# A change to a kernel

A Trainium2 kernel in Tile for eight cores. Each change is traced through the code before it is run; then its result is given, and at the end why.

## The inputs

From the reference program:

~~~python
kernel_name = 'mk_macaron_d1_jaxref_r4_499d14'
~~~

The reference program's inputs, by name, type and shape, before any split over the cores:

~~~text
L0_attn_x: bfloat16 [16, 512, 256]
L0_attn_norm_w: bfloat16 [256]
L0_attn_norm_b: bfloat16 [256]
L0_attn_Win: bfloat16 [256, 1024]
L0_attn_conv_w: bfloat16 [512, 1, 4]
L0_attn_conv_b: bfloat16 [512]
L0_attn_dt_w: bfloat16 [512, 512]
L0_attn_dt_b: bfloat16 [512]
L0_attn_A_log: bfloat16 [512, 64]
L0_attn_D: bfloat16 [512]
L0_attn_Bp: bfloat16 [512, 64]
L0_attn_Cp: bfloat16 [512, 64]
L0_attn_Wout: bfloat16 [512, 256]
L0_ffn_kernel: bfloat16 [256, 256]
L0_ffn_bias: bfloat16 [256]
L0_ffn_a: bfloat16 [256, 16]
L0_ffn_b: bfloat16 [16, 256]
~~~

## The kernel

This version passes the check below.

~~~python
from contextlib import ExitStack
from concourse import bass, mybir
from concourse.replica_groups import get_cc_xor_peer_info
BF = mybir.dt.bfloat16
F32 = mybir.dt.float32
I32 = mybir.dt.int32
ALU = mybir.AluOpType
AF = mybir.ActivationFunctionType
ET = mybir.EngineType
AX = mybir.AxisListType
P = 128
NB = 2
T = 512
NT = NB * T
DM = 256
DI = 512
NS = 64
NJ = 8
TB = 32
NBLK = T // TB
NQ = TB // 8
SL = 512 // TB
SB = 16
QS = TB // SB
NU = NS * 8 // (SL * QS)
LEAD = SB + 2
PIECES = (154, 154, 154)
OFFS = (0, 154, 308, 462)
PL = 462
NP = DI - PL
XG = 8
EPS = 1e-5
MAGIC = 12582912.0
SEND = tuple((j,) for j in range(NJ))
HALF = (slice(0, 64), slice(64, 128))
def input_shard_spec():
    return {"L0_attn_x": (("core_a", "core_b", "hbm"), None, None)}
def kernel(tc, ins, outs):
    nc = tc.nc
    V, S, G, PE = nc.vector, nc.scalar, nc.gpsimd, nc.tensor
    x = ins["L0_attn_x"]
    w = {k[len("L0_attn_"):] if k.startswith("L0_attn_") else k[len("L0_"):]: v for k, v in ins.items()}
    out = outs[0]
    with ExitStack() as top:
        cp = top.enter_context(tc.sbuf_pool(name="const", bufs=1))
        ident = cp.tile([P, P], BF, name="ident")
        id64 = cp.tile([P, 64], BF, name="id64")
        perm = cp.tile([P, P], BF, name="perm")
        mask16 = cp.tile([P, SL], BF, name="mask16")
        negh = cp.tile([P, NJ], F32, name="negh")
        V.memset(negh[:], -0.5)
        ones = cp.tile([1, P], BF, name="ones")
        weff = cp.tile([P, 2, DM], BF, name="weff")
        hbias = cp.tile([1, DM], BF, name="hbias")
        wout = cp.tile([P, 4, DM], BF, name="wout")
        x1 = cp.tile([P, NJ, DM], F32, name="x1")
        winz = [cp.tile([P, 2, DI], BF, name=f"winz{i}") for i in range(2)]
        dgD = cp.tile([P, 4, P], BF, name="dgD")
        xnT = [cp.tile([P, 2, 4, P], BF, name=f"xnT{jh}") for jh in range(2)]
        hT = [t[:].rearrange("p k j c -> p k (j c)") for t in xnT]
        hTs = [cp.tile([P, 2, 512], BF, name=f"hTs{jh}") for jh in range(2)]
        szT = cp.tile([P, 4, NT], BF, name="szT")
        xsDT = cp.tile([P, 4, NT], BF, name="xsDT")
        ut1 = cp.tile([P, 4, DI], BF, name="ut1")
        uT1 = cp.tile([P, 4, 512], BF, name="uT1")
        uts = [cp.tile([P, DI], BF, name=f"u{j}")[:] for j in range(4)] + [ut1[:, j, :] for j in range(4)]
        bct = cp.tile([P, NJ, 2 * NS], BF, name="bct")
        cb = cp.tile([P, NJ], F32, name="cb")
        ct = cp.tile([P, T], BF, name="ct")
        dtS = cp.tile([P, 8, T], BF, name="dtS")
        aw = cp.tile([P, 8, NQ, NS], BF, name="aw")
        cw = [cp.tile([P, 32, 64], BF, name=f"cw{h}") for h in range(2)]
        def diag_from(dst, n, base, cm, step):
            G.affine_select(out=dst, in_=dst, compare_op=ALU.not_equal, fill=1.0, base=base,
                            pattern=[[step, n]], channel_multiplier=cm)
        work = ExitStack()
        ep = work.enter_context(tc.sbuf_pool(name="decay", bufs=3))
        ddr = [cp.tile([P, 8, SL, TB], BF, name=f"dd{i}") for i in range(2)]
        bp = work.enter_context(tc.sbuf_pool(name="bwin", bufs=3))
        hbm = top.enter_context(tc.tile_pool(name="hbm", bufs=1, space=bass.MemoryType.DRAM))
        bwd = [hbm.tile([P, 32, 64], BF, name=f"bwd{h}") for h in range(2)]
        xsp = work.enter_context(tc.sbuf_pool(name="xs", bufs=3))
        hpool = cp.tile([P, NP], F32, name="hpool")
        cbp = work.enter_context(tc.sbuf_pool(name="cbd", bufs=2))
        bwin, dds, es, ys, cbds, xss = {}, {}, {}, {}, {}, {}
        def prep_half(hb, eng):
            j, hh = divmod(hb, 2)
            bw = bp.tile([P, 32, 64], BF, name="bw")
            eng.tensor_tensor(bw[:], id64[:, hh * 32:hh * 32 + 32].unsqueeze(2).to_broadcast([P, 32, 64]),
                              bct[:, j, 0:NS].unsqueeze(1).to_broadcast([P, 32, 64]), ALU.mult)
            bwin[hb] = bw
        def load_half(hb):
            j, hh = divmod(hb, 2)
            d = bwd[hh][:]
            for b in range(NB):
                p0 = 64 * b + 32 * hh
                dst = bass.AP(d.tensor, d.offset + p0 * 2048, [[2048 + 64, 32], [1, 64]])
                nc.sync.dma_start(out=dst, in_=bct[p0:p0 + 32, j, 0:NS])
            bw = bp.tile([P, 32, 64], BF, name="bw")
            nc.sync.dma_start(out=bw[:], in_=d)
            bwin[hb] = bw
        def load_dd(k):
            dd = ddr[k % 2]
            for c in range(SL):
                nc.sync.dma_start(out=dd[c::SL, :, c, :], in_=dtS[c::SL, :, k * TB:(k + 1) * TB])
            dds[k] = dd
        def prep_cw(hb, eng):
            hh = hb % 2
            flat = cw[hh][:].rearrange("p a b -> p (a b)")
            dst = bass.AP(flat.tensor, flat.offset + 32 * hh, [list(flat.ap[0]), [65, 32]])
            if eng is S:
                S.activation(dst, ct[:, hb * 32:hb * 32 + 32], AF.Copy)
            else:
                eng.tensor_copy(dst, ct[:, hb * 32:hb * 32 + 32])
        def prep_cb(j, eng):
            c = cbp.tile([P, 64], BF, name="cbd")
            if eng is S:
                S.activation(c[:], id64[:], AF.Copy, scale=cb[:, j:j + 1])
            else:
                eng.tensor_scalar(c[:], id64[:], cb[:, j:j + 1], None, ALU.mult)
            cbds[j] = c
        def prep_dd(k, eng, mask):
            dd = ddr[k % 2]
            for e in range(8):
                eng.tensor_tensor(dd[:, e], mask, dtS[:, e, k * TB:(k + 1) * TB].unsqueeze(1).to_broadcast([P, SL, TB]), ALU.mult)
            dds[k] = dd
        with work:
            ap = work.enter_context(tc.psum_pool(name="a", bufs=2))
            def decay_unit(u, pool=None, touch=None):
                n, i = divmod(u, NU)
                k, o = divmod(n * SB, TB)
                if i == 0:
                    es[n] = ep.tile([P, SB, DI], BF, name="E")
                e, q = divmod(i * QS, NQ)
                a = (ap if pool is None else pool).tile([P, 512], F32, name="a" if pool is None else "pm")
                if touch is not None:
                    kt, c = touch
                    PE.matmul(a[HALF[0], 0:16], lhsT=aw[HALF[1], 0, 0, :], rhs=dds[kt][HALF[1], 0, c, 0:16],
                              start=True, stop=True, skip_group_check=True)
                for qi in range(QS):
                    for s in range(2):
                        PE.matmul(a[HALF[s], qi * SL * SB:(qi + 1) * SL * SB], lhsT=aw[HALF[1 - s], e, q + qi, :],
                                  rhs=dds[k][HALF[1 - s], e, :, o:o + SB], start=True, stop=True, skip_group_check=True)
                d0 = e * 64 + q * SL
                S.activation(es[n][:, :, d0:d0 + SL * QS].rearrange("p t d -> p d t"),
                             a[:].rearrange("p (d t) -> p d t", t=SB), AF.Exp)
            with ExitStack() as pre:
                pp = pre.enter_context(tc.sbuf_pool(name="pre", bufs=1))
                psT = pre.enter_context(tc.psum_pool(name="psT", bufs=2))
                psM = pre.enter_context(tc.psum_pool(name="psM", bufs=4))
                xa = [pp.tile([P, 4, DM], BF, name=f"xa{jh}") for jh in range(2)]
                def load_x(jh):
                    for b in range(NB):
                        nc.sync.dma_start(out=xa[jh][HALF[b]],
                                          in_=x[b, jh * 256:(jh + 1) * 256].rearrange("(j t) m -> t j m", t=64))
                kw = pp.tile([P, 2, DM], BF, name="kw")
                S.dma_start(out=kw[:], in_=w["ffn_kernel"][:, :].rearrange("(k p) f -> p k f", p=P))
                load_x(0)
                la = pp.tile([P, 2, 16], BF, name="la")
                S.dma_start(out=la[:], in_=w["ffn_a"][:, :].rearrange("(k p) f -> p k f", p=P))
                lb = pp.tile([16, DM], BF, name="lb")
                S.dma_start(out=lb[:], in_=w["ffn_b"][:, :])
                bias_raw = pp.tile([1, DM], BF, name="bias_raw")
                S.dma_start(out=bias_raw[:], in_=w["ffn_bias"][:].unsqueeze(0))
                win = pp.tile([P, 2, DI], BF, name="win")
                winr = w["Win"][:, :].rearrange("(k p) f -> p k f", p=P)
                nc.sync.dma_start(out=win[:], in_=winr[:, :, 0:DI])
                load_x(1)
                al = pp.tile([P, 8, NS], BF, name="al")
                for h in range(2):
                    S.dma_start(out=al[HALF[h]], in_=w["A_log"][:, :].rearrange("(k p) f -> p k f", p=64))
                vr = pp.tile([16, P], BF, name="vr")
                for i, nm in enumerate(("conv_b", "dt_b", "D")):
                    nc.sync.dma_start(out=vr[4 * i:4 * i + 4, :], in_=w[nm][:].rearrange("(k p) -> k p", p=P))
                nc.sync.dma_start(out=vr[12:14, :], in_=w["norm_w"][:].rearrange("(k p) -> k p", p=P))
                nc.sync.dma_start(out=vr[14:16, :], in_=w["norm_b"][:].rearrange("(k p) -> k p", p=P))
                cvr = pp.tile([4, P * 4], BF, name="cvr")
                nc.sync.dma_start(out=cvr[:], in_=w["conv_w"][:, 0, :].rearrange("(k p) f -> k (p f)", p=P))
                dtw = pp.tile([P, 4, DI], BF, name="dtw")
                nc.sync.dma_start(out=dtw[:], in_=w["dt_w"][:, :].rearrange("(k p) f -> p k f", p=P))
                bcw = pp.tile([P, 4, 2 * NS], BF, name="bcw")
                nc.sync.dma_start(out=bcw[:, :, 0:NS], in_=w["Bp"][:, :].rearrange("(k p) f -> p k f", p=P))
                nc.sync.dma_start(out=bcw[:, :, NS:2 * NS], in_=w["Cp"][:, :].rearrange("(k p) f -> p k f", p=P))
                for i in range(2):
                    for h in range(2):
                        nc.sync.dma_start(out=winz[i][HALF[h]], in_=winr[HALF[h ^ i], :, DI:2 * DI])
                nc.sync.dma_start(out=wout[:], in_=w["Wout"][:, :].rearrange("(k p) f -> p k f", p=P))
                vv = pp.tile([P, 32], F32, name="vv")
                am = pp.tile([P, 1], F32, name="am")
                amb = pp.tile([P, 1], BF, name="amb")
                g1 = pp.tile([1, 1], F32, name="g1")
                g1b = pp.tile([1, 1], BF, name="g1b")
                laT = pp.tile([16, 2, P], BF, name="laT")
                sc = pp.tile([P, 8], F32, name="sc")
                mx, s0, shi, slo, inv, nh, nl, rr = (sc[:, i:i + 1] for i in range(8))
                qc = pp.tile([P, 2 * DM], F32, name="qc")
                qd = pp.tile([P, 2 * DM], F32, name="qd")
                mq = pp.tile([P, NQ], F32, name="mq")
                mfull = pp.tile([P, SL, TB], BF, name="mfull")
                warm = pp.tile([P, 1], F32, name="warm")
                st = pp.tile([P, NJ, 6], F32, name="st")
                mv = pp.tile([P, NJ, 2], F32, name="mv")
                rs = pp.tile([P, NJ], F32, name="rs")
                xn = [pp.tile([P, 4, DM], BF, name=f"xn{jh}") for jh in range(2)]
                st2 = pp.tile([P, NJ, 6], F32, name="st2")
                mv2 = pp.tile([P, NJ, 2], F32, name="mv2")
                rs2 = pp.tile([P, NJ], F32, name="rs2")
                dg = pp.tile([P, 4, 4, P], BF, name="dg")
                xp = [pp.tile([P, 4, NB, 259], BF, name=f"xp{jh}") for jh in range(2)]
                xsT = xsDT
                dtT = [pp.tile([P, 4, 512], BF, name=f"dtT{jh}") for jh in range(2)]
                af = dtT[1][:].rearrange("p d t -> p (d t)")[:, 0:1024].bitcast(F32).rearrange("p (k s) -> p k s", k=8)
                bcp = qc[:].rearrange("p (j s) -> p j s", j=NJ)
                kwf = kw[:].rearrange("p k f -> p (k f)")
                def tok(jh):
                    return slice(jh * 512, (jh + 1) * 512)
                def split_b(ap):
                    return ap.rearrange("p (j b t) -> p j b t", b=NB, t=64)
                def ln1_stats(jh, jjs):
                    for jj in jjs:
                        j = jh * 4 + jj
                        V.bn_stats(st[:, j, :], xa[jh][:, jj, :])
                        V.bn_aggr(mv[:, j, :], st[:, j, :])
                def ln1_rs(jh):
                    r = slice(jh * 4, jh * 4 + 4)
                    V.tensor_scalar(rs[:, r], mv[:, r, 1], EPS, None, ALU.add)
                    G.tensor_tensor(rs[:, r], rs[:, r], negh[:, r], ALU.pow)
                def ln1_apply(jh):
                    pt = psT.tile([P, 1024], BF, name="pt")
                    for jj in range(4):
                        j = jh * 4 + jj
                        V.tensor_scalar(xn[jh][:, jj, :], xa[jh][:, jj, :], mv[:, j, 0:1], rs[:, j:j + 1], ALU.subtract, ALU.mult)
                        for k in range(2):
                            PE.transpose(pt[:, (k * 4 + jj) * P:(k * 4 + jj + 1) * P], xn[jh][:, jj, k * P:(k + 1) * P], ident[:])
                    S.activation(xnT[jh][:], pt[:].rearrange("p (k j c) -> p k j c", k=2, j=4), AF.Copy)
                def split(hi, lo, src):
                    V.tensor_single_scalar(hi.bitcast(I32), src.bitcast(I32), -4096, ALU.bitwise_and)
                    V.tensor_sub(lo, src, hi)
                def ffn1(jh, jp):
                    pm = psM.tile([P, 512], F32, name="pm")
                    for i in range(2):
                        jj = jp * 2 + i
                        o = pm[:, i * DM:(i + 1) * DM]
                        PE.matmul(o, lhsT=ident[:], rhs=xa[jh][:, jj, :], start=True, stop=False)
                        PE.matmul(o, lhsT=ones[:], rhs=hbias[:], start=False, stop=False)
                        for k in range(2):
                            PE.matmul(o, lhsT=xnT[jh][:, k, jj, :], rhs=weff[:, k, :], start=False, stop=(k == 1))
                    j = jh * 4 + jp * 2
                    S.activation(x1[:, j:j + 2, :], pm[:].rearrange("p (j f) -> p j f", j=2), AF.Copy)
                    return pm
                def ln2_stats(jh, jp, pm):
                    j0 = jh * 4 + jp * 2
                    for j in range(j0, j0 + 2):
                        V.bn_stats(st2[:, j, :], pm[:, (j - j0) * DM:(j - j0 + 1) * DM])
                    for j in range(j0, j0 + 2):
                        V.bn_aggr(mv2[:, j, :], st2[:, j, :])
                    r = slice(j0, j0 + 2)
                    V.tensor_scalar(rs2[:, r], mv2[:, r, 1], 1.0 + EPS, EPS * EPS, ALU.mult, ALU.add)
                    G.tensor_tensor(rs2[:, r], rs2[:, r], negh[:, r], ALU.pow)
                pts = {}
                def ln2_apply(jh):
                    pt = psT.tile([P, 1024], BF, name="pt")
                    for jj in range(4):
                        j = jh * 4 + jj
                        V.tensor_scalar(xn[jh][:, jj, :], x1[:, j, :], mv2[:, j, 0:1], rs2[:, j:j + 1], ALU.subtract, ALU.mult)
                        for k in range(2):
                            PE.transpose(pt[:, (k * 4 + jj) * P:(k * 4 + jj + 1) * P], xn[jh][:, jj, k * P:(k + 1) * P], ident[:])
                    pts[jh] = pt
                def ln2_close(jh):
                    pt = pts[jh]
                    S.activation(hT[jh][:, 0, :], pt[:, 0:512], AF.Identity, scale=vv[:, 12:13], bias=vv[:, 14:15])
                    V.tensor_scalar(hT[jh][:, 1, :], pt[:, 512:1024], vv[:, 13:14], vv[:, 15:16], ALU.mult, ALU.add)
                def inproj(jh):
                    for d in range(4):
                        pm = psM.tile([P, 512], F32, name="pm")
                        for k in range(2):
                            PE.matmul(pm[:], lhsT=win[:, k, d * P:(d + 1) * P], rhs=hT[jh][:, k, :], start=(k == 0), stop=(k == 1))
                        dst = xp[jh][:, d, :, 3:259].rearrange("p b (j t) -> p j b t", t=64)
                        if d % 2 == 0:
                            V.tensor_copy(dst, split_b(pm[:]))
                        else:
                            S.activation(dst, split_b(pm[:]), AF.Copy)
                    if jh == 0:
                        G.tensor_copy(xp[1][:, :, :, 0:3], xp[0][:, :, :, 256:259])
                def conv(jh, ds):
                    for d in ds:
                        pm = psM.tile([P, 512], F32, name="pm")
                        for k in range(4):
                            PE.matmul(pm[:], lhsT=dg[:, d, k, :],
                                      rhs=xp[jh][:, d, :, k:k + 256].rearrange("p b (j t) -> p j b t", t=64),
                                      start=(k == 0), stop=(k == 3))
                        S.activation(xsT[:, d, tok(jh)], pm[:], AF.Silu, bias=vv[:, d:d + 1])
                def dtproj(jh):
                    for d in range(4):
                        pm = psM.tile([P, 512], F32, name="pm")
                        for k in range(4):
                            PE.matmul(pm[:], lhsT=dtw[:, k, d * P:(d + 1) * P], rhs=xsT[:, k, tok(jh)], start=(k == 0), stop=(k == 3))
                        S.activation(dtT[jh][:, d, :], pm[:], AF.Softplus, bias=vv[:, 4 + d:5 + d])
                def dt_by_state(jh, eng):
                    for b in range(NB):
                        for g in range(2):
                            eng.tensor_copy(dtS[HALF[1 - b], g::2, jh * 256:(jh + 1) * 256].rearrange("p d (j t) -> p d j t", t=64),
                                            dtT[jh][HALF[g], :, :].rearrange("p d (j b t) -> p d j b t", b=NB, t=64)[:, :, :, b, :])
                uv = [dtT[0][:].rearrange("p d (h c) -> p d h c", h=2), uT1[:].rearrange("p d (h c) -> p d h c", h=2)]
                def make_u(jh, eng):
                    eng.tensor_tensor(uv[jh], dtT[jh][:].rearrange("p d (h c) -> p d h c", h=2),
                                      xsT[:, :, tok(jh)].rearrange("p d (h c) -> p d h c", h=2), ALU.mult)
                def u_by_token(jh, jj):
                    pt = psT.tile([P, 1024], BF, name="pt")
                    for d in range(4):
                        PE.transpose(pt[:, d * P:(d + 1) * P], uv[jh][:, d, jj // 2, (jj % 2) * P:(jj % 2 + 1) * P], ident[:])
                    V.tensor_copy(uts[jh * 4 + jj], pt[:, 0:DI])
                def make_bc(jh):
                    pm = psM.tile([P, 512], F32, name="pm")
                    for jj in range(4):
                        j = jh * 4 + jj
                        for k in range(4):
                            PE.matmul(pm[:, jj * P:(jj + 1) * P], lhsT=xsT[:, k, j * P:(j + 1) * P], rhs=bcw[:, k, :],
                                      start=(k == 0), stop=(k == 3))
                    V.tensor_copy(bct[:, jh * 4:jh * 4 + 4, :], pm[:].rearrange("p (j f) -> p j f", j=4))
                def make_ct(jh):
                    pm = psM.tile([P, 512], F32, name="pm")
                    for b in range(NB):
                        for k in range(4):
                            PE.matmul(pm[HALF[b], 0:256], lhsT=bcw[:, k, NS:2 * NS], rhs=split_b(xsT[:, k, tok(jh)])[:, :, b, :],
                                      start=(k == 0), stop=(k == 3))
                    V.tensor_copy(ct[:, jh * 256:(jh + 1) * 256], pm[:, 0:256])
                def make_cb(jh):
                    js = slice(jh * 4, jh * 4 + 4)
                    G.tensor_tensor(bcp[:, js], bct[:, js, 0:NS], bct[:, js, NS:2 * NS], ALU.mult)
                    n = NS // 2
                    while n >= 1:
                        o = bcp[:, js, 0:n] if n > 1 else cb[:, js].unsqueeze(2)
                        G.tensor_tensor(o, bcp[:, js, 0:n], bcp[:, js, n:2 * n], ALU.add)
                        n //= 2
                def filler(n):
                    pm = psM.tile([P, 512], F32, name="pm")
                    for _ in range(n):
                        PE.matmul(pm[:], lhsT=ident[:], rhs=win[:, 0, 0:512], start=True, stop=True)
                with tc.manual_schedule(engines={ET.PE, ET.DVE, ET.Activation, ET.Pool}):
                    V.memset(ones[:], 1.0)
                    V.memset(xp[0][:, :, :, 0:3], 0.0)
                    V.memset(warm[:], 0.0)
                    G.memset(ident[:], 0.0)
                    diag_from(ident[:], P, 0, 1, -1)
                    G.memset(id64[:], 0.0)
                    diag_from(id64[:], 64, 0, 1, -1)
                    diag_from(id64[:], 64, -64, 1, -1)
                    V.tensor_reduce(out=am[:], in_=kwf, axis=AX.X, op=ALU.max, apply_absolute_value=True)
                    V.tensor_copy(amb[:], am[:])
                    pt = psT.tile([P, 1024], BF, name="pt")
                    PE.transpose(pt[0:1, 0:P], amb[:], ident[:])
                    ln1_stats(0, (0, 1))
                    V.reduce_max(out=g1[:], in_=pt[0:1, 0:P], axis=AX.X)
                    V.tensor_copy(g1b[:], g1[:])
                    pm = psM.tile([P, 512], F32, name="pm")
                    PE.matmul(pm[:, 0:1], lhsT=ones[:], rhs=g1b[:], start=True, stop=True)
                    ln1_stats(0, (2, 3))
                    ln1_rs(0)
                    pt = psT.tile([P, 1024], BF, name="pt")
                    for k in range(2):
                        PE.transpose(pt[0:16, k * P:(k + 1) * P], la[:, k, :], ident[:])
                    S.activation(laT[:], pt[0:16, 0:2 * P].rearrange("p (k f) -> p k f", k=2), AF.Copy, scale=0.5)
                    pl = psM.tile([P, 512], F32, name="pm")
                    for k in range(2):
                        PE.matmul(pl[:, k * DM:(k + 1) * DM], lhsT=laT[:, k, :], rhs=lb[:], start=True, stop=True)
                    V.tensor_copy(mx, pm[:, 0:1])
                    V.tensor_scalar(s0, mx, 1.0 / 7.0, None, ALU.mult)
                    split(shi, slo, s0)
                    V.scalar_tensor_tensor(rr, shi, -7.0, mx, ALU.mult, ALU.add)
                    V.scalar_tensor_tensor(rr, slo, -7.0, rr, ALU.mult, ALU.add)
                    V.scalar_tensor_tensor(s0, rr, 1.0 / 7.0, s0, ALU.mult, ALU.add)
                    V.reciprocal(inv, s0)
                    V.tensor_scalar(qc[:], kwf, inv, -0.5, ALU.mult, ALU.add)
                    ln1_apply(0)
                    split(shi, slo, s0)
                    V.tensor_scalar(nh, shi, -1.0, None, ALU.mult)
                    V.tensor_scalar(nl, slo, -1.0, None, ALU.mult)
                    V.tensor_scalar(rr, s0, 0.5, None, ALU.mult)
                    V.tensor_scalar(qc[:], qc[:], MAGIC, MAGIC, ALU.add, ALU.subtract)
                    V.tensor_scalar(qc[:], qc[:], 0.5, None, ALU.add)
                    V.scalar_tensor_tensor(qd[:], qc[:], nh, kwf, ALU.mult, ALU.add)
                    V.scalar_tensor_tensor(qd[:], qc[:], nl, qd[:], ALU.mult, ALU.add)
                    V.scalar_tensor_tensor(qd[:], qd[:], inv, qc[:], ALU.mult, ALU.add)
                    V.tensor_scalar(qd[:], qd[:], MAGIC, MAGIC, ALU.add, ALU.subtract)
                    V.tensor_scalar(qd[:], qd[:], -8.0, 7.0, ALU.max, ALU.min)
                    V.scalar_tensor_tensor(weff[:].rearrange("p k f -> p (k f)"), qd[:], rr, pl[:], ALU.mult, ALU.add)
                    pt = psT.tile([P, 1024], BF, name="pt")
                    PE.transpose(pt[:, 0:16], vr[:], ident[0:16, 0:16])
                    for f in range(4):
                        PE.transpose(pt[:, 16 + 4 * f:20 + 4 * f], cvr[:].rearrange("k (p f) -> k p f", f=4)[:, :, f], ident[0:4, 0:4])
                    S.activation(hbias[:], bias_raw[:], AF.Copy, scale=0.5)
                    S.activation(vv[:], pt[:, 0:32], AF.Copy)
                    S.activation(af, al[:], AF.Exp)
                    S.activation(warm[:], warm[:], AF.Silu)
                    def taps(d):
                        for k in range(4):
                            S.activation(dg[:, d, k, :], ident[:], AF.Copy, scale=vv[:, 16 + 4 * k + d:17 + 4 * k + d])
                    taps(0)
                    taps(1)
                    G.memset(ddr[1][:], 0.0)
                    for h in range(2):
                        nc.sync.dma_start(out=bwd[h][:], in_=ddr[1][:].rearrange("p e c t -> p (e c t)")[:, 0:2048].rearrange("p (a b) -> p a b", b=64))
                    G.memset(perm[:], 0.0)
                    diag_from(perm[:], P, -64, 1, -1)
                    diag_from(perm[:], P, 64, 1, -1)
                    filler(9)
                    pma = ffn1(0, 0)
                    pmb = ffn1(0, 1)
                    taps(2)
                    taps(3)
                    for d in range(4):
                        S.activation(dgD[:, d, :], ident[:], AF.Copy, scale=vv[:, 8 + d:9 + d])
                    filler(4)
                    ln1_stats(1, (0, 1, 2, 3))
                    ln2_stats(0, 0, pma)
                    ln2_stats(0, 1, pmb)
                    ln1_rs(1)
                    ln2_apply(0)
                    ln1_apply(1)
                    ln2_close(0)
                    filler(3)
                    inproj(0)
                    pma = ffn1(1, 0)
                    pmb = ffn1(1, 1)
                    ln2_stats(1, 0, pma)
                    ln2_stats(1, 1, pmb)
                    conv(0, (0, 1, 2))
                    ln2_apply(1)
                    ln2_close(1)
                    conv(0, (3,))
                    inproj(1)
                    for h in range(2):
                        G.memset(cw[h][:], 0.0)
                    V.tensor_add(mask16[:], id64[:, 0:16], id64[:, 16:32])
                    for q in range(2, 4):
                        V.tensor_add(mask16[:], mask16[:], id64[:, q * 16:(q + 1) * 16])
                    G.tensor_copy(mfull[:], mask16[:].unsqueeze(2).to_broadcast([P, SL, TB]))
                    V.tensor_reduce(out=mq[:], in_=id64[:].rearrange("p (q r) -> p q r", r=SL), axis=AX.X, op=ALU.add)
                    for q in range(NQ):
                        V.tensor_scalar(aw[:, :, q, :], af, mq[:, q:q + 1], -1.0, ALU.mult, ALU.mult)
                    conv(1, range(4))
                    dtproj(0)
                    dt_by_state(0, V)
                    load_dd(1)
                    prep_dd(0, V, mfull[:])
                    dtproj(1)
                    make_bc(0)
                    make_ct(0)
                    prep_half(0, G)
                    load_half(1)
                    make_u(0, V)
                    make_cb(0)
                    todo = iter(range(LEAD))
                    def units(n):
                        for _ in range(n):
                            i = next(todo)
                            decay_unit(i, psM if i % 3 else None)
                    units(4)
                    u_by_token(0, 0)
                    units(2)
                    make_bc(1)
                    units(1)
                    make_ct(1)
                    make_u(1, V)
                    for d in range(4):
                        nc.sync.dma_start_transpose(ut1[:, :, d * P:(d + 1) * P], uT1[:, d, :])
                    make_cb(1)
                    units(2)
                    u_by_token(0, 1)
                    u_by_token(0, 2)
                    u_by_token(0, 3)
                    dt_by_state(1, V)
                    units(3)
                    pm = psM.tile([P, 512], F32, name="pm")
                    px = pm[:, 0:XG * NP].rearrange("p (t c) -> p t c", t=XG)
                    for t in range(XG):
                        for s in range(2):
                            PE.matmul(px[HALF[s], t, :], lhsT=bwin[0][HALF[s], t, :], rhs=uts[0][HALF[s], PL:DI],
                                      start=True, stop=True, skip_group_check=True)
                    xss[0] = xsp.tile([P, XG, NP], BF, name="xs")
                    S.activation(xss[0][:], px, AF.Copy)
                    prep_cw(0, V)
                    prep_cb(0, V)
                    units(4)
                    for d in range(2):
                        pt = psT.tile([P, 512], F32, name="pt")
                        for k in range(2):
                            PE.matmul(pt[:], lhsT=winz[0][:, k, d * P:(d + 1) * P], rhs=hT[1][:, k, :], start=(k == 0), stop=(k == 1))
                        V.tensor_copy(szT[:, d, 512:1024], pt[:])
                    units(LEAD - 16)
                    for jh in range(2):
                        for h in range(2):
                            nc.sync.dma_start(out=hTs[jh][HALF[h]], in_=hT[jh][HALF[1 - h]])
            evp = top.enter_context(tc.sbuf_pool(name="every", bufs=1, side="right"))
            every = [evp.tile([P, 8, len(js) * DM], BF, name=f"every{i}") for i, js in enumerate(SEND)]
            with ExitStack() as scan:
                gp = scan.enter_context(tc.sbuf_pool(name="g", bufs=12, reuse_waits="tile"))
                hp = scan.enter_context(tc.psum_pool(name="h", bufs=4, reuse_waits="tile"))
                yp = scan.enter_context(tc.psum_pool(name="y", bufs=1, reuse_waits="tile"))
                xpp = scan.enter_context(tc.psum_pool(name="xin", bufs=1, reuse_waits="tile"))
                xps = {}
                def xin(t):
                    gi, r = divmod(t, XG)
                    if r == 0:
                        xps[gi] = xpp.tile([P, XG, NP], F32, name="xin")
                    for s in range(2):
                        PE.matmul(xps[gi][HALF[s], r, :], lhsT=bwin[t // 32][HALF[s], t % 32, :],
                                  rhs=uts[t // 64][HALF[s], PL:DI], start=True, stop=True, skip_group_check=True)
                    if r == XG - 1:
                        xss[gi] = xsp.tile([P, XG, NP], BF, name="xs")
                        S.activation(xss[gi][:], xps[gi][:], AF.Copy)
                def outer(t, p):
                    h = hp.tile([P, 512], F32, name="h")
                    n = PIECES[p]
                    for s in range(2):
                        PE.matmul(h[HALF[s], :n], lhsT=bwin[t // 32][HALF[s], t % 32, :],
                                  rhs=uts[t // 64][HALF[s], OFFS[p]:OFFS[p + 1]],
                                  start=True, stop=(t == 0), skip_group_check=True)
                    return h
                def yjob(j, lhsT, src, half, start=False):
                    c = slice(0, DI) if half is None else slice(half * 256, half * 256 + 256)
                    for s in range(2):
                        PE.matmul(ys[j][HALF[1 - s], c], lhsT=lhsT[HALF[s]], rhs=src[HALF[s], c],
                                  start=start, stop=False, skip_group_check=True)
                def ynext(t, n, lag):
                    while n > 0 and pend and pend[0][0] <= t - lag:
                        ty, half = pend[0]
                        j = ty // 64
                        first = ty % 64 == 0 and j not in ys
                        if first:
                            if n < 2 or (ty and t < ty + 4):
                                return
                            ys[j] = yp.tile([P, DI], F32, name="y")
                        if half is None and n < 2:
                            pend[0:1] = [(ty, 0), (ty, 1)]
                            half = 0
                        n -= 2 if half is None else 1
                        pend.pop(0)
                        if (first and ty == 0) or half in (2, 3):
                            yjob(j, cbds[j], uts[j], None if first else half - 2, first)
                        else:
                            yjob(j, cw[(ty // 32) % 2][:, ty % 32, :], gs[ty], half, first)
                            if first:
                                pend[0:0] = [(ty, 2), (ty, 3)]
                        if ty % 64 == 63 and half != 0:
                            S.activation(uts[j], ys[j][:], AF.Copy)
                zt = [None]
                def zpair(m):
                    i, q = divmod(m, 4)
                    jh, d = divmod(i, 4)
                    k, part = divmod(q, 2)
                    if q == 0:
                        zt[0] = ap.tile([P, 512], F32, name="a")
                    for s in range(2):
                        sw = part ^ s
                        PE.matmul(zt[0][HALF[1 - s]], lhsT=winz[sw][HALF[s], k, d * P + 64 * (1 - s):d * P + 64 * (2 - s)],
                                  rhs=(hTs[jh] if sw else hT[jh])[HALF[s], k, :], start=(q == 0), stop=(q == 3),
                                  skip_group_check=True)
                    if q == 3:
                        S.activation(szT[:, d, jh * 512:(jh + 1) * 512], zt[0][:], AF.Silu)
                with tc.manual_schedule(engines={ET.PE, ET.DVE, ET.Activation, ET.Pool}):
                    G.tensor_copy(hpool[:], xss[0][:, 0, :])
                    hs = [outer(0, p) for p in range(3)]
                    nxt = outer(1, 0)
                    pend, gs = [(0, None)], {}
                    made = LEAD
                    zdone = 0
                    for t in range(1, T):
                        k, r = divmod(t, TB)
                        g = gp.tile([P, DI], BF, name="g")
                        G.tensor_tensor(g[:, PL:DI], hpool[:], es[t // SB][:, t % SB, PL:DI], ALU.mult)
                        if t < T - 1:
                            G.tensor_tensor(hpool[:], g[:, PL:DI], xss[t // XG][:, t % XG, :], ALU.add)
                        for p in range(3):
                            n = PIECES[p]
                            V.tensor_tensor(g[:, OFFS[p]:OFFS[p + 1]], hs[p][:, :n], es[t // SB][:, t % SB, OFFS[p]:OFFS[p + 1]], ALU.mult)
                            if t < T - 1:
                                h = nxt
                                for s in range(2):
                                    PE.matmul(h[HALF[s], :n], lhsT=id64[HALF[s], :], rhs=g[HALF[s], OFFS[p]:OFFS[p + 1]],
                                              start=False, stop=True, skip_group_check=True)
                                hs[p] = h
                                tn, pn = (t, p + 1) if p < 2 else (t + 1, 0)
                                if tn < T - 1:
                                    nxt = outer(tn, pn)
                            if p == 0:
                                ynext(t, 2, 2)
                            if p == 1 and made < NU * T // SB:
                                kd, m = divmod(made, NU * TB // SB)
                                decay_unit(made, touch=(kd + 1, m % SL) if m >= SL + 8 and kd + 1 < NBLK else None)
                                made += 1
                                if made % (NU * TB // SB) == 0:
                                    kd = made // (NU * TB // SB) + 1
                                    if kd < NBLK:
                                        load_dd(kd)
                            elif p == 1 and zdone < 16:
                                zpair(zdone)
                                zdone += 1
                            elif p == 2:
                                ynext(t, 1, 3)
                            if p == 2 and r % XG < XG // 2:
                                t0 = (t // XG + 1) * XG + 2 * (r % XG)
                                if t == 1:
                                    xin(XG)
                                    xin(XG + 1)
                                for tx in (t0, t0 + 1):
                                    if tx < T:
                                        xin(tx)
                        if r == 2 and k + 2 < NBLK:
                            load_half(k + 2)
                        if r == 20 and 2 <= k < 2 + len(SEND):
                            ev = every[k - 2]
                            nc.sync.dma_start(out=ev[:].rearrange("p r f -> p (r f)"),
                                              in_=xsDT[:].rearrange("p d t -> p (d t)")[:, 0:8 * len(SEND[k - 2]) * DM])
                        if r == 10 and k + 1 < NBLK:
                            prep_cw(k + 1, S)
                            if k % 2 == 0 and k + 2 < NBLK:
                                prep_cb((k + 2) // 2, S)
                        pend.append((t, None))
                        gs[t] = g
                    assert zdone == 16
                    while pend:
                        ynext(2 * T, 2, 2)
        tc.no_sync_barrier()
        with ExitStack() as post:
            qp = post.enter_context(tc.sbuf_pool(name="post", bufs=5, reuse_waits="tile"))
            qs = post.enter_context(tc.sbuf_pool(name="posts", bufs=1))
            psA = post.enter_context(tc.psum_pool(name="psA", bufs=2, reuse_waits="tile"))
            psB = post.enter_context(tc.psum_pool(name="psB", bufs=2, reuse_waits="tile"))
            psC = post.enter_context(tc.psum_pool(name="psC", bufs=1, reuse_waits="tile"))
            psF = post.enter_context(tc.psum_pool(name="psF", bufs=1, reuse_waits="tile"))
            psD = post.enter_context(tc.psum_pool(name="psD", bufs=2, reuse_waits="tile"))
            mine = [qs.tile([P, len(js), DM], BF, name=f"mine{i}") for i, js in enumerate(SEND)]
            obs, x2s, mvs, x2Ts = {}, {}, {}, {}
            def keep_warm():
                pw = psF.tile([P, 512], F32, name="pw")
                for d in range(2):
                    PE.matmul(pw[:], lhsT=ident[:], rhs=szT[:, d, 0:512], start=True, stop=True)
            def s_z(d):
                pz = psF.tile([P, 512], F32, name="pw")
                for k in range(2):
                    PE.matmul(pz[:], lhsT=winz[0][:, k, d * P:(d + 1) * P], rhs=hT[1][:, k, :], start=(k == 0), stop=(k == 1))
                S.activation(szT[:, d, 512:1024], pz[:], AF.Silu)
            def s_gate(j):
                ya = psA.tile([P, 4, P], F32, name="ya")
                for d in range(4):
                    PE.matmul(ya[:, d, :], lhsT=uts[j][:, d * P:(d + 1) * P], rhs=perm[:], start=True, stop=False)
                    PE.matmul(ya[:, d, :], lhsT=dgD[:, d, :], rhs=xsDT[:, d, j * P:(j + 1) * P], start=False, stop=True)
                obs[j] = ya
            def s_mul(j):
                yg = qp.tile([P, 4, P], BF, name="yg")
                V.tensor_tensor(yg[:], obs[j][:], szT[:, :, j * P:(j + 1) * P], ALU.mult)
                obs[j] = yg
            def s_proj(j):
                yg = obs[j]
                ob = psB.tile([P, DM], F32, name="ob")
                for d in range(4):
                    PE.matmul(ob[:], lhsT=yg[:, d, :], rhs=wout[:, d, :], start=(d == 0), stop=(d == 3))
                obs[j] = ob
            def s_add(j):
                x2s[j] = qp.tile([P, DM], F32, name="x2")
                V.tensor_add(x2s[j][:], obs[j][:], x1[:, j, :])
            def s_stat(j):
                mvs[j] = (qp.tile([P, 6], F32, name="st3"), qp.tile([P, 2], F32, name="mv3"), qp.tile([P, 1], F32, name="rs3"))
                V.bn_stats(mvs[j][0][:], x2s[j][:])
            def s_aggr(j):
                st3, mv3, rs3 = mvs[j]
                V.bn_aggr(mv3[:], st3[:])
            def s_root(j):
                st3, mv3, rs3 = mvs[j]
                V.tensor_scalar(rs3[:], mv3[:, 1:2], EPS, None, ALU.add)
                G.tensor_tensor(rs3[:], rs3[:], negh[:, 0:1], ALU.pow)
            def s_scale(j):
                st3, mv3, rs3 = mvs[j]
                x2n = qp.tile([P, DM], BF, name="x2n")
                nm3 = qp.tile([P, 1], F32, name="nm3")
                V.scalar_tensor_tensor(nm3[:], mv3[:, 0:1], -1.0, rs3[:], ALU.mult, ALU.mult)
                S.activation(x2n[:], x2s[j][:], AF.Identity, bias=nm3[:], scale=rs3[:])
                mvs[j] = x2n
            def s_turn(j):
                x2n = mvs[j]
                pt = psC.tile([P, 2, P], BF, name="ptc")
                for k in range(2):
                    PE.transpose(pt[:, k, :], x2n[:, k * P:(k + 1) * P], ident[:])
                x2T = qp.tile([P, 2, P], BF, name="x2T")
                S.activation(x2T[:], pt[:], AF.Copy)
                x2Ts[j] = x2T
            def s_ffn(j):
                pf = psD.tile([P, DM], F32, name="pf")
                PE.matmul(pf[:], lhsT=ones[:], rhs=hbias[:], start=True, stop=False)
                for k in range(2):
                    PE.matmul(pf[:], lhsT=x2Ts[j][:, k, :], rhs=weff[:, k, :], start=False, stop=(k == 1))
                obs[j] = pf
            def s_out(j):
                i = next(i for i, js in enumerate(SEND) if j in js)
                V.tensor_add(mine[i][:, j - SEND[i][0], :], obs[j][:], x2s[j][:])
                return i if j == SEND[i][-1] else None
            with tc.collective(replica_groups=[list(range(8))], shared_outs=[e[:] for e in every], sems=len(SEND)) as cc:
                def send(i):
                    root = None
                    for arm in tc.SwitchCoreId([ET.Pool], n=256):
                        me = arm.logical % 8
                        to = get_cc_xor_peer_info(arm.logical, me, node_id_4=arm.node_id_4)
                        cc.remote_dma(every[i][:, me, :], mine[i][:].rearrange("p j f -> p (j f)"), remote_sem=cc.sems[i],
                                      pid=to.peer_pid, routing_id=to.peer_routing_id, dma_engine_mask=to.peer_dma_mask)
                        if me == 0:
                            n = sum(bin(get_cc_xor_peer_info(arm.logical + q, q, node_id_4=arm.node_id_4).peer_dma_mask).count("1")
                                    for q in range(8))
                            cc.wait_inc(cc.sems[i], n, acquire=[every[i][:]])
                def receive(i):
                    for jj, j in enumerate(SEND[i]):
                        for b in range(NB):
                            nc.sync.dma_start(out=out[b::2, j * 64:(j + 1) * 64, :].rearrange("r t m -> t r m"),
                                          in_=every[i][HALF[b], :, jj * DM:(jj + 1) * DM])
                with tc.manual_schedule(engines={ET.PE, ET.DVE, ET.Activation}):
                    s_gate(0)
                    for step in range(NJ + 3):
                        now, old = step < NJ, 0 <= step - 1 < NJ
                        if now:
                            s_mul(step)
                        if step + 1 < NJ:
                            s_gate(step + 1)
                        if step >= 3:
                            s_ffn(step - 3)
                        if now:
                            s_proj(step)
                        if old:
                            s_stat(step - 1)
                        if 0 <= step - 2 < NJ:
                            s_scale(step - 2)
                        if old:
                            s_aggr(step - 1)
                        if step >= 3:
                            i = s_out(step - 3)
                            if i is not None:
                                send(i)
                        if old:
                            s_root(step - 1)
                        if now:
                            s_add(step)
                        if step < 2:
                            c = szT[:, step, 512:1024]
                            S.activation(c, c, AF.Silu)
                            s_z(step + 2)
                        if 0 <= step - 2 < NJ:
                            if step >= NJ:
                                keep_warm()
                            s_turn(step - 2)
                for i in range(len(SEND)):
                    receive(i)
~~~

## The check

Each version is built for the chip and then run in the instruction-level simulator with its race detector on. The run must end, and the outputs must be finite and agree with the reference within bounds. A version can fail by a data race, a semaphore race, a deadlock, NaN or inf, wrong values, a read of memory that it has not written, or a refusal by the build. The simulator fills memory that was never written with NaN and refuses most reads of bytes that still belong to an earlier tile. Tile gives a tile its slot at its first write; tiles of one tag take their slots in the order in which the code first writes them, while other ready work may be reordered; a deadlock over slots is found when the kernel is built. The race detector takes semaphore waits and drains, with what follows from them, as order. Queue order serves between TensorE's matmuls and transposes, except in the row-tile case below; on another engine it does not order a compute instruction's write after an earlier compute instruction's read, whatever the distance. It also counts as data races, when nothing orders them, two engines on one PSUM bank and 32-partition quadrant, reads included; two matmuls from different row tiles of one tiling mode into one bank and quadrant; and two Pool instructions in which different Q7 cores both read or both write the same 16 partitions, the cores being counted from each operand's start partition. A wait on an engine's compute instruction covers its earlier compute instructions. Most reads of SBUF or PSUM bytes last written under another tensor's name are refused, padding included.

## Change 1, to the kernel above

~~~diff
--- before.py
+++ after.py
@@ -82,6 +82,7 @@
         xsp = work.enter_context(tc.sbuf_pool(name="xs", bufs=3))
         hpool = cp.tile([P, NP], F32, name="hpool")
         cbp = work.enter_context(tc.sbuf_pool(name="cbd", bufs=2))
+        obs = {}
         bwin, dds, es, ys, cbds, xss = {}, {}, {}, {}, {}, {}
         def prep_half(hb, eng):
             j, hh = divmod(hb, 2)
@@ -456,22 +457,30 @@
                         for _ in range(n):
                             i = next(todo)
                             decay_unit(i, psM if i % 3 else None)
-                    units(4)
+                    def zproj(d):
+                        pt = psT.tile([P, 512], F32, name="pt")
+                        for k in range(2):
+                            PE.matmul(pt[:], lhsT=winz[0][:, k, d * P:(d + 1) * P], rhs=hT[1][:, k, :], start=(k == 0), stop=(k == 1))
+                        V.tensor_copy(szT[:, d, 512:1024], pt[:])
+                    units(5)
                     u_by_token(0, 0)
+                    units(1)
+                    make_bc(1)
                     units(2)
-                    make_bc(1)
+                    make_ct(1)
                     units(1)
-                    make_ct(1)
+                    u_by_token(0, 1)
+                    units(1)
+                    u_by_token(0, 2)
+                    units(1)
+                    u_by_token(0, 3)
                     make_u(1, V)
                     for d in range(4):
                         nc.sync.dma_start_transpose(ut1[:, :, d * P:(d + 1) * P], uT1[:, d, :])
                     make_cb(1)
-                    units(2)
-                    u_by_token(0, 1)
-                    u_by_token(0, 2)
-                    u_by_token(0, 3)
-                    dt_by_state(1, V)
-                    units(3)
+                    prep_cw(0, V)
+                    prep_cb(0, V)
+                    units(1)
                     pm = psM.tile([P, 512], F32, name="pm")
                     px = pm[:, 0:XG * NP].rearrange("p (t c) -> p t c", t=XG)
                     for t in range(XG):
@@ -480,20 +489,17 @@
                                       start=True, stop=True, skip_group_check=True)
                     xss[0] = xsp.tile([P, XG, NP], BF, name="xs")
                     S.activation(xss[0][:], px, AF.Copy)
-                    prep_cw(0, V)
-                    prep_cb(0, V)
-                    units(4)
-                    for d in range(2):
-                        pt = psT.tile([P, 512], F32, name="pt")
-                        for k in range(2):
-                            PE.matmul(pt[:], lhsT=winz[0][:, k, d * P:(d + 1) * P], rhs=hT[1][:, k, :], start=(k == 0), stop=(k == 1))
-                        V.tensor_copy(szT[:, d, 512:1024], pt[:])
-                    units(LEAD - 16)
+                    zproj(0)
+                    units(2)
+                    zproj(1)
+                    dt_by_state(1, V)
+                    units(LEAD - 14)
                     for jh in range(2):
                         for h in range(2):
                             nc.sync.dma_start(out=hTs[jh][HALF[h]], in_=hT[jh][HALF[1 - h]])
             evp = top.enter_context(tc.sbuf_pool(name="every", bufs=1, side="right"))
             every = [evp.tile([P, 8, len(js) * DM], BF, name=f"every{i}") for i, js in enumerate(SEND)]
+            ygs = [evp.tile([P, 4, P], BF, name=f"yg{j}") for j in range(2)]
             with ExitStack() as scan:
                 gp = scan.enter_context(tc.sbuf_pool(name="g", bufs=12, reuse_waits="tile"))
                 hp = scan.enter_context(tc.psum_pool(name="h", bufs=4, reuse_waits="tile"))
@@ -545,6 +551,11 @@
                                 pend[0:0] = [(ty, 2), (ty, 3)]
                         if ty % 64 == 63 and half != 0:
                             S.activation(uts[j], ys[j][:], AF.Copy)
+                def gate(j, ya):
+                    for d in range(4):
+                        PE.matmul(ya[:, d, :], lhsT=uts[j][:, d * P:(d + 1) * P], rhs=perm[:], start=True, stop=False)
+                        PE.matmul(ya[:, d, :], lhsT=dgD[:, d, :], rhs=xsDT[:, d, j * P:(j + 1) * P], start=False, stop=True)
+                    obs[j] = ya
                 zt = [None]
                 def zpair(m):
                     i, q = divmod(m, 4)
@@ -599,6 +610,8 @@
                                 zdone += 1
                             elif p == 2:
                                 ynext(t, 1, 3)
+                            if t == T - 1 and p < 2:
+                                gate(p, ap.tile([P, 512], F32, name="a")[:].rearrange("p (d c) -> p d c", d=4))
                             if p == 2 and r % XG < XG // 2:
                                 t0 = (t // XG + 1) * XG + 2 * (r % XG)
                                 if t == 1:
@@ -619,6 +632,9 @@
                                 prep_cb((k + 2) // 2, S)
                         pend.append((t, None))
                         gs[t] = g
+                    for j in range(2):
+                        V.tensor_tensor(ygs[j][:], obs[j], szT[:, :, j * P:(j + 1) * P], ALU.mult)
+                        obs[j] = ygs[j]
                     assert zdone == 16
                     while pend:
                         ynext(2 * T, 2, 2)
@@ -632,7 +648,7 @@
             psF = post.enter_context(tc.psum_pool(name="psF", bufs=1, reuse_waits="tile"))
             psD = post.enter_context(tc.psum_pool(name="psD", bufs=2, reuse_waits="tile"))
             mine = [qs.tile([P, len(js), DM], BF, name=f"mine{i}") for i, js in enumerate(SEND)]
-            obs, x2s, mvs, x2Ts = {}, {}, {}, {}
+            x2s, mvs, x2Ts = {}, {}, {}
             def keep_warm():
                 pw = psF.tile([P, 512], F32, name="pw")
                 for d in range(2):
@@ -643,14 +659,12 @@
                     PE.matmul(pz[:], lhsT=winz[0][:, k, d * P:(d + 1) * P], rhs=hT[1][:, k, :], start=(k == 0), stop=(k == 1))
                 S.activation(szT[:, d, 512:1024], pz[:], AF.Silu)
             def s_gate(j):
-                ya = psA.tile([P, 4, P], F32, name="ya")
-                for d in range(4):
-                    PE.matmul(ya[:, d, :], lhsT=uts[j][:, d * P:(d + 1) * P], rhs=perm[:], start=True, stop=False)
-                    PE.matmul(ya[:, d, :], lhsT=dgD[:, d, :], rhs=xsDT[:, d, j * P:(j + 1) * P], start=False, stop=True)
-                obs[j] = ya
+                gate(j, psA.tile([P, 4, P], F32, name="ya")[:])
             def s_mul(j):
+                if j < 2:
+                    return
                 yg = qp.tile([P, 4, P], BF, name="yg")
-                V.tensor_tensor(yg[:], obs[j][:], szT[:, :, j * P:(j + 1) * P], ALU.mult)
+                V.tensor_tensor(yg[:], obs[j], szT[:, :, j * P:(j + 1) * P], ALU.mult)
                 obs[j] = yg
             def s_proj(j):
                 yg = obs[j]
@@ -714,13 +728,12 @@
                             nc.sync.dma_start(out=out[b::2, j * 64:(j + 1) * 64, :].rearrange("r t m -> t r m"),
                                           in_=every[i][HALF[b], :, jj * DM:(jj + 1) * DM])
                 with tc.manual_schedule(engines={ET.PE, ET.DVE, ET.Activation}):
-                    s_gate(0)
                     for step in range(NJ + 3):
                         now, old = step < NJ, 0 <= step - 1 < NJ
                         if now:
                             s_mul(step)
-                        if step + 1 < NJ:
-                            s_gate(step + 1)
+                        if step + 2 < NJ:
+                            s_gate(step + 2)
                         if step >= 3:
                             s_ffn(step - 3)
                         if now:
@@ -731,12 +744,12 @@
                             s_scale(step - 2)
                         if old:
                             s_aggr(step - 1)
+                        if old:
+                            s_root(step - 1)
                         if step >= 3:
                             i = s_out(step - 3)
                             if i is not None:
                                 send(i)
-                        if old:
-                            s_root(step - 1)
                         if now:
                             s_add(step)
                         if step < 2:
~~~

### Trace

1. The diff, hunk by hunk.
   - `obs = {}` moves up to kernel level.
   - In the pre-phase, `zproj(d)` wraps the old z loop (psT tag `pt`, szT columns 512:1024). The `units` counts change. `u_by_token(0,1..3)` moves before `make_u(1, V)`. `prep_cw(0, V)` and `prep_cb(0, V)` move before the px block. `dt_by_state(1, V)` moves after `zproj(1)`.
   - `evp` gains `ygs`, two bf16 tiles of [128,4,128].
   - `gate(j, ya)` is defined in the scan and called at t = 511 for p = 0 and 1, on tiles of pool `a`.
   - After the t loop, two VectorE multiplies fill `ygs`.
   - In the tail, `s_gate` calls `gate`, `s_mul` returns early for j < 2, the gates run two steps ahead, and `s_root` precedes `s_out`/`send`.

2. Does the unit iterator run out or fall short? The calls are 5, 1, 2, 1, 1, 1, 1, 2 and LEAD-14 = 4. The sum is 18, and LEAD = SB + 2 = 18. `next(todo)` is therefore called exactly 18 times, and `made = LEAD` in the scan still agrees.

3. Do the units find their inputs? With NU = 512/(16·2) = 16, units 0-15 have n = 0, k = 0, o = 0. Units 16 and 17 have n = 1, k = 0, o = 16. All read `dds[0]`, which `prep_dd(0, V, mfull[:])` fills from dtS columns 0:32, written by `dt_by_state(0, V)`. No pre-phase unit touches columns 256:512.

4. Is the later `dt_by_state(1, V)` still in time, with its source intact? It reads dtT[1] and writes dtS columns 256:512. `make_u(1, V)` only reads dtT[1], because uv[1] is uT1; the in-place overwrite is uv[0] = dtT[0], whose by-state copy came earlier. The alias `af` was consumed by the aw loop before `dtproj(1)`. The first reader of the late columns is `load_dd(8)`, deep in the scan. `load_dd(1)` takes 32:64. The move is harmless.

5. The moved token transposes: `u_by_token(0, jj)` transposes uv[0], written by `make_u(0, V)`, and copies to uts[1..3]. Nothing between old and new place writes dtT[0] or these uts. `prep_cw(0)` reads ct columns 0:32 from `make_ct(0)` into cw[0], whose zeroing by `G.memset(cw[h][:], 0.0)` is earlier. `prep_cb(0)` reads cb[:, 0:1] from `make_cb(0)`. The px matmuls read bwin[0] and uts[0], both written earlier still.

6. Could the new order wedge slots? In psM the tiles are units with i % 3 nonzero, then bc, ct and px in turn. Each tile's reader (an Exp, a V copy or the px Copy) is written directly after its matmuls. The psT order is u00, u01, u02, u03, z0, z1, each followed at once by `V.tensor_copy`. The VectorE work inserted between (`make_u`, `prep_cw`, `prep_cb`, `dt_by_state`) depends on nothing issued after it. No instruction waits on a later one of its own queue, so there is no cycle.

7. Is szT ready for `ygs`? The multiplies read columns 0:128 and 128:256, all four d. `zpair(m)` has i = m // 4 in 0..3, so jh = 0 and d = 0..3, writing columns 0:512 through Silu. One unit is made per t: made goes from 18 at t = 1 to 512 after t = 494. The pairs run at t = 495..510, so the last Silu is written at t = 510, before the multiplies. The in-place Silu in tail steps 0 and 1 covers 512:1024 only.

8. Pool `a` at t = 511: neither `elif p == 1 and zdone < 16` nor a decay unit fires, so the only tiles are those of `gate(0)` and `gate(1)`. With two slots, gate(0) takes the slot of z tile i = 2, read at t = 506, and gate(1) takes that of i = 3, read at t = 510. Both Silus precede in ScalarE order and need no gate. Two live `ya` tiles fit two slots, and nothing else asks for one afterwards.

9. Does uts[0] or uts[1] hold y by then? `S.activation(uts[j], ys[j][:], AF.Copy)` fires for ty = 63 and 127. With the lag of a few steps in `ynext`, both are issued hundreds of steps before t = 511. Scan reads of u at these indices (`outer`, `xin`, `yjob`) belong to t < 128. perm and dgD come from the pre-phase, and xsDT from `conv`. The same bytes that the tail used to read are read here.

10. PSUM rules in the gate: each d opens with start=True and closes before the next d opens. Per the Trainium skill's PSUM page, first_mm clears bits and not data, so the finished columns survive. The matmuls use all 128 rows, while the previous z tile used 64-row tiles; the Silu read lies between, and the slot release makes PE wait for it. The VectorE multiply has one PSUM input and one SBUF input, writes bf16 to SBUF, and its shapes are all [128,4,128]. VectorE reading bank a0 could meet PE writing that same bank only through a later tile, and the next user is a tail pool, ordered by the release.

11. Space: `ygs` adds 2 × 1024 B. During the scan the pools are const 94912, decay 49152, bwin 12288, xs 2400, cbd 256, every 32768, ygs 2048 and g 12288. The sum is 206112 B. The Trainium skill's SBUF page leaves about 208 KiB, so about 6,700 B remain. The PSUM count is still 2+4+1+1 = 8 banks.

12. The tail: step 0 skips the multiply, gates j = 2, and `s_proj(0)` reads `ygs[0]` through obs[0]. Step 1 gates j = 3. At step 2, `s_mul(2)` frees the first psA slot and then gate(4) takes it. At step 5, gate(7) is the last, since 6 + 2 is not below 8. psA never needs a third live tile.
    obs[j] passes in turn through the `ya` AP, yg, ob and pf. `s_mul` uses `obs[j]` without `[:]`, matching the AP passed as `psA.tile(...)[:]`. For j < 2, obs holds the `ygs` tile, and `yg[:, d, :]` indexes it alike.

13. `s_root` before `send`: s_root(step-1) needs s_aggr(step-1), written just above it. s_scale(step-2) ran before it and replaced mvs[step-2], a different key. At step 8, root(7) is issued, and scale(7) follows at step 9. Its Pool pow is now written ahead of the same step's switch block and depends on VectorE alone. `mine[i]` is still written by `s_out` before `send(i)`.

14. Weighing: no count, slot, producer or bank fails. The riskiest new access is the scan-end `V.tensor_tensor(ygs[j][:], obs[j], szT[...])`. It is closed by zpair finishing at t = 510 (`assert zdone == 16`) and by the gates having the two `a` slots to themselves at t = 511. What remains uncertain is the pool placement around `evp`, where `ygs` is first written late over the old pre-phase bytes and relies on Tile's release waits. The forecast is that the version will pass.

Verdict before the run: it passes the check (chance of passing: 90 in 100).

### Result

The version passed the check.

## Why change 1 passed

A near version deadlocked:

~~~text
concourse.bass_interp.DeadlockException: Deadlock detected!
Core 0, ins I-17454, BassTilePoolBoundary (release boundary of pool a) from kernel.py::128 deadlocked waiting for instruction I-17518, InstTensorTensor from kernel.py::661 to complete in instruction I-17454
Core 0, ins I-17454, BassTilePoolBoundary (release boundary of pool a) from kernel.py::128 deadlocked waiting for instruction I-17495, InstTensorTensor from kernel.py::661 to complete in instruction I-17454
Core 0, ins I-17454, BassTilePoolBoundary (release boundary of pool a) from kernel.py::128 deadlocked waiting for instruction I-23025, BassTileRelease from test.py::544 to start in instruction I-17454
[cut]
~~~

From that version to this one:

~~~diff
--- before.py
+++ after.py
@@ -500,4 +500,5 @@
             evp = top.enter_context(tc.sbuf_pool(name="every", bufs=1, side="right"))
             every = [evp.tile([P, 8, len(js) * DM], BF, name=f"every{i}") for i, js in enumerate(SEND)]
+            ygs = [evp.tile([P, 4, P], BF, name=f"yg{j}") for j in range(2)]
             with ExitStack() as scan:
                 gp = scan.enter_context(tc.sbuf_pool(name="g", bufs=12, reuse_waits="tile"))
@@ -632,4 +633,7 @@
                         pend.append((t, None))
                         gs[t] = g
+                    for j in range(2):
+                        V.tensor_tensor(ygs[j][:], obs[j], szT[:, :, j * P:(j + 1) * P], ALU.mult)
+                        obs[j] = ygs[j]
                     assert zdone == 16
                     while pend:
@@ -658,4 +662,6 @@
                 gate(j, psA.tile([P, 4, P], F32, name="ya")[:])
             def s_mul(j):
+                if j < 2:
+                    return
                 yg = qp.tile([P, 4, P], BF, name="yg")
                 V.tensor_tensor(yg[:], obs[j], szT[:, :, j * P:(j + 1) * P], ALU.mult)
~~~

The easiest place to break is the lifetime of the two `gate` results. They are written at t = 511 into tiles of `ap`, a pool entered on `work`. `with work:` ends before `tc.no_sync_barrier()` and the tail, so pool `a` closes there.

The line that keeps it right is `V.tensor_tensor(ygs[j][:], obs[j], szT[:, :, j * P:(j + 1) * P], ALU.mult)`, run for j = 0 and 1 after the t loop and inside the scan. It is the last read of either `a` tile. `obs[j] = ygs[j]` then hands on SBUF tiles of `evp`, which is entered on `top` and outlives `work`, and `if j < 2: return` removes the tail's multiplies for j = 0 and 1.

The near version lacks these lines. Its `s_mul(0)` and `s_mul(1)` read the `a` tiles in the tail. Its message has the "release boundary of pool a" waiting for two InstTensorTensor, I-17518 and I-17495, both from line 661, which by the last hunk's header is the multiply of `s_mul`, so those two multiplies, and for the start of BassTileRelease I-23025. The boundary needs readers that are traced after it; that they in turn stand behind the boundary is likely, as the message is cut. The rule, that a pool's boundary waits for its tiles' last readers, comes from the message. The scheduled inputs also hold: `zpair` ends at t = 510, and both `a` slots are free for the gates.

On a chip. No chip run of this version is shown, and a pass in the simulator leaves that open.

The trace in hindsight. Steps 7 and 8 decided the data side: 16 pairs at t = 495 to 510, then two `a` tiles in two slots. The counts recompute: 18 units, 206112 B, 8 banks.

The trace is incomplete, though. Step 10 says only that "the next user is a tail pool, ordered by the release", and step 14 credits the slots. Neither says that pool `a` closes with `work`, so that a read in the tail would hold the boundary. Step 14's doubt about `ygs` over "old pre-phase bytes" rested on unseen pool placement; the result settles it for the simulator.

To carry over. When a change starts tail work early in tiles of a pool that closes before the tail, check that every reader of those tiles is traced before the pool's context ends, and that what is handed on lives in a pool that outlasts it.
